# Rescheduling the per-engine program order of the software-pipelined heads loop (Pool, PE, ACT and DVE streams)

A Trainium2 kernel in raw Bass, reviewed for correctness before it was run.

## The reference

~~~python
import numpy as np
import jax
import jax.numpy as jnp
def _softmax(x, axis=-1):
    return jax.nn.softmax(x, axis=axis)
def _gelu(x):
    return jax.nn.gelu(x, approximate=True)
def _silu(x):
    return jax.nn.silu(x)
def _sigmoid(x):
    return jax.nn.sigmoid(x)
def _layernorm(x, axis=-1, eps=1e-05):
    m = jnp.mean(x, axis=axis, keepdims=True)
    v = jnp.var(x, axis=axis, keepdims=True)
    return (x - m) / jnp.sqrt(v + eps)
def _scatter_add(tgt, idx, src, axis=0):
    return tgt.at[idx].add(src)
def _segment_sum(src, seg, n):
    return jax.ops.segment_sum(src, seg, n)
kernel_name = 'mk_prb_d1_jaxref_r8_7717f1'
def setup_inputs(seed: int=0):
    np.random.seed(seed)
    _w = jnp.asarray
    def _L0_attn_setup():
        import jax, jax.numpy as jnp
        import numpy as np
        EPS_NORM = 1e-05
        EPS_L2 = 1e-06
        CHUNK = 128
        def _short_conv(x, w):
            K = w.shape[1]
            T = x.shape[1]
            xp = jnp.pad(x, ((0, 0), (K - 1, 0), (0, 0)))
            y = sum((xp[:, i:i + T, :] * w[:, i] for i in range(K)))
            return jax.nn.silu(y)
        def _l2norm(x):
            return x * jax.lax.rsqrt(jnp.sum(x * x, axis=-1, keepdims=True) + EPS_L2)
        def _kda_scan(q, k, v, gk, beta):
            B, T, H, Dk = q.shape
            Dv = v.shape[-1]
            NC = T // CHUNK
            def c4(x):
                return jnp.transpose(x.reshape(B, NC, CHUNK, H, x.shape[-1]), (1, 2, 0, 3, 4))
            qc, kc, vc, gc = (c4(q), c4(k), c4(v), c4(gk))
            bc = jnp.transpose(beta.reshape(B, NC, CHUNK, H), (1, 2, 0, 3))
            def step(S, inp):
                q_t, k_t, v_t, g_t, b_t = inp
                S = S * jnp.exp(g_t)[..., None]
                err = v_t - jnp.einsum('bhk,bhkv->bhv', k_t, S)
                S = S + b_t[..., None, None] * (k_t[..., None] * err[..., None, :])
                o_t = jnp.einsum('bhk,bhkv->bhv', q_t, S)
                return (S, o_t)
            @jax.checkpoint
            def chunk_fn(S, xs):
                return jax.lax.scan(step, S, xs)
            S0 = jnp.zeros((B, H, Dk, Dv), q.dtype)
            _, o = jax.lax.scan(chunk_fn, S0, (qc, kc, vc, gc, bc))
            return jnp.transpose(o.reshape(T, B, H, Dv), (1, 0, 2, 3))
        def _forward(hidden_states, q_w, k_w, v_w, q_conv_w, k_conv_w, v_conv_w, f_w1, f_w2, b_w, A_log, dt_bias, g_w1, g_w2, g_b2, o_norm_w, o_w):
            B, T, D = hidden_states.shape
            H = A_log.shape[0]
            Dv = o_norm_w.shape[0]
            Dk = q_w.shape[1] // H
            q = _short_conv(hidden_states @ q_w, q_conv_w).reshape(B, T, H, Dk)
            k = _short_conv(hidden_states @ k_w, k_conv_w).reshape(B, T, H, Dk)
            v = _short_conv(hidden_states @ v_w, v_conv_w).reshape(B, T, H, Dv)
            g = (hidden_states @ f_w1 @ f_w2).reshape(B, T, H, Dk)
            gk = -jnp.exp(A_log)[:, None] * jax.nn.softplus(g + dt_bias.reshape(H, Dk))
            beta = jax.nn.sigmoid(hidden_states @ b_w)
            q = _l2norm(q) * Dk ** (-0.5)
            k = _l2norm(k)
            o = _kda_scan(q, k, v, gk, beta)
            gate = (hidden_states @ g_w1 @ g_w2 + g_b2).reshape(B, T, H, Dv)
            o = o * jax.lax.rsqrt(jnp.mean(o * o, axis=-1, keepdims=True) + EPS_NORM) * o_norm_w
            o = o * jax.nn.sigmoid(gate)
            return o.reshape(B, T, H * Dv) @ o_w
        key = jax.random.key(seed)
        B, T, D = (2, 512, 256)
        H, Dk, Dv = (16, 128, 128)
        KD, VD = (H * Dk, H * Dv)
        Kc = 4
        ks = jax.random.split(key, 16)
        s = 0.02
        n = lambda kk, sh: jax.random.normal(kk, sh, jnp.float32) * s
        return dict(hidden_states=jax.random.normal(ks[0], (B, T, D), jnp.float32), q_w=n(ks[1], (D, KD)), k_w=n(ks[2], (D, KD)), v_w=n(ks[3], (D, VD)), q_conv_w=n(ks[4], (KD, Kc)), k_conv_w=n(ks[5], (KD, Kc)), v_conv_w=n(ks[6], (VD, Kc)), f_w1=n(ks[7], (D, Dv)), f_w2=n(ks[8], (Dv, KD)), b_w=n(ks[9], (D, H)), A_log=jnp.log(jax.random.uniform(ks[10], (H,), jnp.float32, 1.0, 16.0)), dt_bias=jnp.zeros((KD,), jnp.float32), g_w1=n(ks[11], (D, Dv)), g_w2=n(ks[12], (Dv, VD)), g_b2=jnp.zeros((VD,), jnp.float32), o_norm_w=jnp.ones((Dv,), jnp.float32), o_w=n(ks[13], (VD, D)))
    _L0_attn_in = _L0_attn_setup()
    def _L0_ffn_setup():
        import jax, jax.numpy as jnp
        import numpy as np
        HIDDEN = 256
        INTER = 1024
        SCALE = 64.0
        def fwht(x):
            orig_shape = x.shape
            n = orig_shape[-1]
            x = x.reshape(-1, n)
            h = 1
            while h < n:
                x = x.reshape(-1, n // (2 * h), 2, h)
                a, b = (x[:, :, 0, :], x[:, :, 1, :])
                x = jnp.stack([a + b, a - b], axis=2).reshape(-1, n)
                h *= 2
            return (x / jnp.sqrt(jnp.asarray(n, x.dtype))).reshape(orig_shape)
        key = jax.random.key(seed)
        ks = jax.random.split(key, 8)
        inp = jax.random.normal(ks[0], (4, 256, HIDDEN), dtype=jnp.float32)
        SU_ug = jnp.where(jax.random.bernoulli(ks[1], 0.5, (HIDDEN,)), 1.0, -1.0).astype(jnp.float32)
        SU_dp = jnp.where(jax.random.bernoulli(ks[2], 0.5, (INTER,)), 1.0, -1.0).astype(jnp.float32)
        Wscale_ug = jax.random.uniform(ks[3], (2 * INTER,), jnp.float32, 0.5, 1.5)
        Wscale_dp = jax.random.uniform(ks[4], (HIDDEN,), jnp.float32, 0.5, 1.5)
        W_up = jax.random.normal(ks[5], (INTER, HIDDEN), dtype=jnp.float32) * 0.02
        W_gate = jax.random.normal(ks[6], (INTER, HIDDEN), dtype=jnp.float32) * 0.02
        W_down = jax.random.normal(ks[7], (HIDDEN, INTER), dtype=jnp.float32) * 0.02
        return {'input': inp, 'SU_ug': SU_ug, 'SU_dp': SU_dp, 'Wscale_ug': Wscale_ug, 'Wscale_dp': Wscale_dp, 'W_up': W_up, 'W_gate': W_gate, 'W_down': W_down}
    _L0_ffn_in = _L0_ffn_setup()
    _d = {'L0_attn_hidden_states': _L0_attn_in['hidden_states'], 'L0_attn_q_w': _L0_attn_in['q_w'], 'L0_attn_k_w': _L0_attn_in['k_w'], 'L0_attn_v_w': _L0_attn_in['v_w'], 'L0_attn_q_conv_w': _L0_attn_in['q_conv_w'], 'L0_attn_k_conv_w': _L0_attn_in['k_conv_w'], 'L0_attn_v_conv_w': _L0_attn_in['v_conv_w'], 'L0_attn_f_w1': _L0_attn_in['f_w1'], 'L0_attn_f_w2': _L0_attn_in['f_w2'], 'L0_attn_b_w': _L0_attn_in['b_w'], 'L0_attn_A_log': _L0_attn_in['A_log'], 'L0_attn_dt_bias': _L0_attn_in['dt_bias'], 'L0_attn_g_w1': _L0_attn_in['g_w1'], 'L0_attn_g_w2': _L0_attn_in['g_w2'], 'L0_attn_g_b2': _L0_attn_in['g_b2'], 'L0_attn_o_norm_w': _L0_attn_in['o_norm_w'], 'L0_attn_o_w': _L0_attn_in['o_w'], 'L0_ffn_SU_ug': _L0_ffn_in['SU_ug'], 'L0_ffn_SU_dp': _L0_ffn_in['SU_dp'], 'L0_ffn_Wscale_ug': _L0_ffn_in['Wscale_ug'], 'L0_ffn_Wscale_dp': _L0_ffn_in['Wscale_dp'], 'L0_ffn_W_up': _L0_ffn_in['W_up'], 'L0_ffn_W_gate': _L0_ffn_in['W_gate'], 'L0_ffn_W_down': _L0_ffn_in['W_down']}
    _x0 = _d['L0_attn_hidden_states']
    _d['L0_attn_hidden_states'] = jax.random.normal(jax.random.fold_in(jax.random.key(seed), 1), (2, 512, 256), dtype=_x0.dtype)
    del _x0
    return _d
def reference(L0_attn_hidden_states, L0_attn_q_w, L0_attn_k_w, L0_attn_v_w, L0_attn_q_conv_w, L0_attn_k_conv_w, L0_attn_v_conv_w, L0_attn_f_w1, L0_attn_f_w2, L0_attn_b_w, L0_attn_A_log, L0_attn_dt_bias, L0_attn_g_w1, L0_attn_g_w2, L0_attn_g_b2, L0_attn_o_norm_w, L0_attn_o_w, L0_ffn_SU_ug, L0_ffn_SU_dp, L0_ffn_Wscale_ug, L0_ffn_Wscale_dp, L0_ffn_W_up, L0_ffn_W_gate, L0_ffn_W_down):
    def _L0_attn_ref(hidden_states, q_w, k_w, v_w, q_conv_w, k_conv_w, v_conv_w, f_w1, f_w2, b_w, A_log, dt_bias, g_w1, g_w2, g_b2, o_norm_w, o_w):
        import jax, jax.numpy as jnp
        import numpy as np
        EPS_NORM = 1e-05
        EPS_L2 = 1e-06
        CHUNK = 128
        def _short_conv(x, w):
            K = w.shape[1]
            T = x.shape[1]
            xp = jnp.pad(x, ((0, 0), (K - 1, 0), (0, 0)))
            y = sum((xp[:, i:i + T, :] * w[:, i] for i in range(K)))
            return jax.nn.silu(y)
        def _l2norm(x):
            return x * jax.lax.rsqrt(jnp.sum(x * x, axis=-1, keepdims=True) + EPS_L2)
        def _kda_scan(q, k, v, gk, beta):
            B, T, H, Dk = q.shape
            Dv = v.shape[-1]
            NC = T // CHUNK
            def c4(x):
                return jnp.transpose(x.reshape(B, NC, CHUNK, H, x.shape[-1]), (1, 2, 0, 3, 4))
            qc, kc, vc, gc = (c4(q), c4(k), c4(v), c4(gk))
            bc = jnp.transpose(beta.reshape(B, NC, CHUNK, H), (1, 2, 0, 3))
            def step(S, inp):
                q_t, k_t, v_t, g_t, b_t = inp
                S = S * jnp.exp(g_t)[..., None]
                err = v_t - jnp.einsum('bhk,bhkv->bhv', k_t, S)
                S = S + b_t[..., None, None] * (k_t[..., None] * err[..., None, :])
                o_t = jnp.einsum('bhk,bhkv->bhv', q_t, S)
                return (S, o_t)
            @jax.checkpoint
            def chunk_fn(S, xs):
                return jax.lax.scan(step, S, xs)
            S0 = jnp.zeros((B, H, Dk, Dv), q.dtype)
            _, o = jax.lax.scan(chunk_fn, S0, (qc, kc, vc, gc, bc))
            return jnp.transpose(o.reshape(T, B, H, Dv), (1, 0, 2, 3))
        def _forward(hidden_states, q_w, k_w, v_w, q_conv_w, k_conv_w, v_conv_w, f_w1, f_w2, b_w, A_log, dt_bias, g_w1, g_w2, g_b2, o_norm_w, o_w):
            B, T, D = hidden_states.shape
            H = A_log.shape[0]
            Dv = o_norm_w.shape[0]
            Dk = q_w.shape[1] // H
            q = _short_conv(hidden_states @ q_w, q_conv_w).reshape(B, T, H, Dk)
            k = _short_conv(hidden_states @ k_w, k_conv_w).reshape(B, T, H, Dk)
            v = _short_conv(hidden_states @ v_w, v_conv_w).reshape(B, T, H, Dv)
            g = (hidden_states @ f_w1 @ f_w2).reshape(B, T, H, Dk)
            gk = -jnp.exp(A_log)[:, None] * jax.nn.softplus(g + dt_bias.reshape(H, Dk))
            beta = jax.nn.sigmoid(hidden_states @ b_w)
            q = _l2norm(q) * Dk ** (-0.5)
            k = _l2norm(k)
            o = _kda_scan(q, k, v, gk, beta)
            gate = (hidden_states @ g_w1 @ g_w2 + g_b2).reshape(B, T, H, Dv)
            o = o * jax.lax.rsqrt(jnp.mean(o * o, axis=-1, keepdims=True) + EPS_NORM) * o_norm_w
            o = o * jax.nn.sigmoid(gate)
            return o.reshape(B, T, H * Dv) @ o_w
        return _forward(hidden_states, q_w, k_w, v_w, q_conv_w, k_conv_w, v_conv_w, f_w1, f_w2, b_w, A_log, dt_bias, g_w1, g_w2, g_b2, o_norm_w, o_w)
    def _L0_ffn_ref(input, SU_ug, SU_dp, Wscale_ug, Wscale_dp, W_up, W_gate, W_down):
        import jax, jax.numpy as jnp
        import numpy as np
        HIDDEN = 256
        INTER = 1024
        SCALE = 64.0
        def fwht(x):
            orig_shape = x.shape
            n = orig_shape[-1]
            x = x.reshape(-1, n)
            h = 1
            while h < n:
                x = x.reshape(-1, n // (2 * h), 2, h)
                a, b = (x[:, :, 0, :], x[:, :, 1, :])
                x = jnp.stack([a + b, a - b], axis=2).reshape(-1, n)
                h *= 2
            return (x / jnp.sqrt(jnp.asarray(n, x.dtype))).reshape(orig_shape)
        n = SU_ug.shape[0]
        x = input.reshape(-1, n)
        x = fwht(x * SU_ug) / SCALE
        x_up = x @ W_up.T * (Wscale_ug[:INTER] * SCALE)
        x_gate = x @ W_gate.T * (Wscale_ug[INTER:] * SCALE)
        x = jax.nn.silu(x_gate) * x_up
        x = fwht(x * SU_dp) / SCALE
        x = x @ W_down.T * (Wscale_dp * SCALE)
        return x.reshape(input.shape)
    x = L0_attn_hidden_states
    xn = _layernorm(x, axis=-1)
    x = x + _L0_attn_ref(xn, L0_attn_q_w, L0_attn_k_w, L0_attn_v_w, L0_attn_q_conv_w, L0_attn_k_conv_w, L0_attn_v_conv_w, L0_attn_f_w1, L0_attn_f_w2, L0_attn_b_w, L0_attn_A_log, L0_attn_dt_bias, L0_attn_g_w1, L0_attn_g_w2, L0_attn_g_b2, L0_attn_o_norm_w, L0_attn_o_w) + _L0_ffn_ref(xn, L0_ffn_SU_ug, L0_ffn_SU_dp, L0_ffn_Wscale_ug, L0_ffn_Wscale_dp, L0_ffn_W_up, L0_ffn_W_gate, L0_ffn_W_down)
    return x
_drawn_inputs = setup_inputs
def setup_inputs(seed=0):
    import zlib
    import numpy as np
    out = dict(_drawn_inputs(seed))
    spreads = {'L0_attn_dt_bias': (0.0, 2.0), 'L0_attn_g_b2': (0.0, 0.8), 'L0_attn_o_norm_w': (1.0, 0.6)}
    factors = {'L0_attn_q_w': 8.0,
     'L0_attn_k_w': 8.0,
     'L0_attn_v_w': 8.0,
     'L0_attn_q_conv_w': 8.0,
     'L0_attn_k_conv_w': 8.0,
     'L0_attn_v_conv_w': 8.0,
     'L0_attn_f_w1': 8.0,
     'L0_attn_f_w2': 8.0,
     'L0_attn_b_w': 8.0,
     'L0_attn_A_log': 8.0,
     'L0_attn_g_w1': 8.0,
     'L0_attn_g_w2': 8.0,
     'L0_attn_o_w': 8.0,
     'L0_ffn_Wscale_ug': 3.96,
     'L0_ffn_Wscale_dp': 5.509}
    for name, (base, spread) in spreads.items():
        noise = np.random.default_rng([zlib.crc32(name.encode()), seed]).standard_normal(out[name].shape)
        drawn = base * np.exp(spread * noise) if base else spread * noise
        out[name] = jnp.asarray(drawn.astype(out[name].dtype))
    for name, factor in factors.items():
        out[name] = (out[name] * factor).astype(out[name].dtype)
    return out
~~~

## The kernel before

This version passed the check below.

Parts that the change does not touch are left out, as marked.

~~~python
from contextlib import ExitStack
import numpy as np
import concourse.bass as bass
from concourse import mybir
F32 = mybir.dt.float32
U32 = mybir.dt.uint32
ALU = mybir.AluOpType
ACT = mybir.ActivationFunctionType
AX_X = mybir.AxisListType.X
P = 128
BATCH, SEQ, D = 2, 512, 256
HEADS = 16
TOK = BATCH * SEQ
NCH = TOK // P
CPB = SEQ // P
KT = D // P
INTER = 1024
FT = INTER // P
TAPS = 4
LEVELS = 7
LOW = 3
SUB = 1 << LOW
HIGH = LEVELS - LOW
C_MASK = 2 * P
C_SPREAD = C_MASK + 64 * LEVELS
C_BLOCK = C_SPREAD + SUB * P
C_STEP = C_BLOCK + P // SUB
CST_COLS = C_STEP + SUB
EPS_LN, EPS_L2, EPS_NORM = 1e-5, 1e-6, 1e-5
A_Q, A_K, A_F2, A_C = 0, KT * P, 2 * KT * P, 2 * KT * P + P
A_COLS = A_C + 16
B_V, B_G2, B_C = 0, KT * P, KT * P + P
B_COLS = B_C + 16
SUB_STEPS = 4 + 2 * (SUB - 1)
SC_PER_HEAD = LEVELS + 2
PJ_PREP, PJ_LEVEL, PJ_SCAN = 5, 3, 3
# ... lines 37 to 42 left out
def setup_block(nc, io, sb, ps, names):
    sem = {n: names.enter_context(nc.semaphore("setup_" + n)) for n in (
# ... lines 45 to 73 left out
    with nc.Block() as block:
# ... lines 75 to 88 left out
        def _(act):
            act.dma_start(ffc[:, 0:288], io["ffn_consts"]).then_inc(sem["ffn_const_loaded"], 16)
            act.dma_start(wd[0][:, :], io["w_down"]).then_inc(sem["down_loaded"], 16)
            for c in range(NCH):
                act.wait_ge(sem["xn_T"], c + 1)
                act.activation(xnT[:, :, c * P:(c + 1) * P],
                               ps[:, 512 * c:512 * c + 2 * P].rearrange("p (k t) -> p k t", k=KT),
                               ACT.Copy).then_inc(sem["xn_T_copied"], 1)
            for n, dst in enumerate((sb["f1T"], sb["g1T"])):
                act.wait_ge(sem["shared"], n + 1)
                act.activation(dst[:, :], ps[:, 1024 * n:1024 * n + 1024], ACT.Copy).then_inc(sem["shared_copied"], 1)
            act.wait_ge(sem["shared"], 3)
            act.activation(beta_tmp, ps[:, 2048:2176], ACT.Exp, scale=-1.0).then_inc(sem["beta_exp"], 1)
            for k in range(KT):
                act.wait_ge(sem["x_had"], k + 1)
                act.activation(x_had[:, k, :], ps[:, 1024 * k:1024 * (k + 1)], ACT.Copy).then_inc(sem["x_had_copied"], 1)
            act.wait_ge(sem["w_scaled"], 1)
            for f in range(FT):
# ... lines 107 to 109 left out
                act.activation(silu_t[f % 2][:, :], ps[:, 2048 * (f % 2):2048 * (f % 2) + 1024], ACT.Silu,
                               scale=wsc16[:, FT + f:FT + f + 1]).then_inc(sem["silu"], 1)
        @block.vector
        def _(dve):
# ... lines 114 to 229 left out
def heads_block(nc, io, sb, ps, names):
    def new(*ns):
        for n in ns:
            sem[n] = names.enter_context(nc.semaphore(n))
    sem = {}
    new("a_rows_loaded0", "a_rows_loaded1", "b_rows_loaded0", "b_rows_loaded1", "c_rows_loaded0", "c_rows_loaded1",
        "zeroed", "stored")
    new("q_proj", "k_proj", "v_proj", "gate_proj", "g_proj", "ssq_ready", "ssk_ready", "vT_ready", "oT_ready",
        "out_ready", "scores_ready", "spread_ready", "tt_ready", "x_ready", "r_prod", "p1_ready", "u_ready", "o_ready", "ds_ready")
    new("pj_free", "sc_free")
# ... lines 240 to 248 left out
    block_mask, step_mask = cst[:, C_BLOCK:C_BLOCK + P // SUB], cst[:, C_STEP:C_STEP + SUB]
    xnT, f1T, g1T, acc = sb["xnT"], sb["f1T"], sb["g1T"], sb["acc"]
    k_s, kq, aq, r_t, k_hat, vn, g_sig = (sb[n] for n in ("k", "kq", "aq", "r_t", "k_hat", "vn", "g_sig"))
    q_s, a_s, v_s, o_raw, oT = (sb[n] for n in ("q", "a", "v", "o_raw", "oT"))
    r_c = sb["r_c"][:, :].rearrange("p (c i) -> p c i", c=NCH)
# ... lines 254 to 256 left out
    state, rhs, u_s = sb["state"], sb["rhs"], sb["u"]
    wa, wb, wc = sb["wa"], sb["wb"], sb["wc"]
    tiny = sb["tiny"]
    nk = [tiny[:, 64 * n:64 * n + 8] for n in range(2)]
# ... lines 261 to 274 left out
    at_low = by_chunk(lv[:, 2 * HIGH * TOK:(2 * HIGH + 1) * TOK])
    raw = [lv[:, (2 * HIGH + 1 + n) * TOK:(2 * HIGH + 2 + n) * TOK] for n in range(2)]
    bc = lv[:, (2 * HIGH + 3) * TOK:(2 * HIGH + 3) * TOK + 512]
    bc_a = bc[:, 0:(SUB - 1) * NCH * (SUB + 1)].rearrange("p (m c i) -> p m c i", m=SUB - 1, c=NCH)
# ... lines 279 to 323 left out
    with nc.Block() as block:
        @block.sync
        def _(sp):
            def loads(i, b, m, s):
# ... lines 328 to 333 left out
                if b:
# ... lines 335 to 338 left out
                    wait(sp, sem["z_relu"], used)
                    sp.dma_start(wa[b[1]][:, :], io["rows_a"][at, :]).then_inc(sem[f"a_rows_loaded{b[1]}"], 16)
                if m:
                    at, used, after = ready_m
                    wait(sp, sem["gate_ready"], used)
                    wait(sp, sem["v_silu"], used)
                    sp.dma_start(wb[m[1]][:, :], io["rows_b"][at, :]).then_inc(sem[f"b_rows_loaded{m[1]}"], 16)
                    wait(sp, sem["v_proj"], after)
                    sp.dma_start(wc[m[1]][:, :], io["o_w"][at, :]).then_inc(sem[f"c_rows_loaded{m[1]}"], 16)
# ... lines 348 to 353 left out
        def _(pool):
# ... lines 355 to 358 left out
            def body(i, b, m, s):
# ... lines 360 to 367 left out
                def output_root():
                    pool.wait_ge(sem["norm_step"], 4 * num(s) + 3)
                    pool.tensor_tensor(rr, ms, inv_root, ALU.pow).then_inc(sem["norm_root"], 1)
                def first_scales():
                    h, p = num(m), m[1]
                    kk, qq = kq[p][:, 0:TOK], kq[p][:, TOK:2 * TOK]
                    wait(pool, sem["o_ready"], 4 * (h - 1))
                    wait(pool, sem["p1_ready"], 3 * (h - 1))
                    wait(pool, sem["k_silu"], h + 1)
                    wait(pool, sem["q_silu"], h + 1)
                    wait(pool, sem["a_ready"], h + 1)
                    pool.tensor_tensor(kk, k_s[p][:, :], a_s[:, :], ALU.mult).then_inc(sem["scaled"], 1)
                    pool.tensor_tensor(qq, q_s[:, :], a_s[:, :], ALU.mult).then_inc(sem["scaled"], 1)
                def scale(l):
                    h, p = num(m), m[1]
                    before = tot_at(l - 1).rearrange("p (n two) -> p n two", two=2)
                    n = TOK >> l
                    pool.wait_ge(sem["scores_ready"], SC_PER_HEAD * h + l + 1)
                    if l == 1:
                        pool.wait_ge(sem["k_sq"], h + 1)
                    pool.wait_ge(sem["scaled"], 23 * h + scaled_count(l - 1))
                    both = kq[p][:, :].rearrange("p (w n two s) -> p w n two s", w=2, two=2, s=1 << (l - 1))[:, :, :, 1, :]
                    pool.tensor_tensor(both, both, before[:, :, 0].unsqueeze(1).unsqueeze(3)
                                       .broadcast_to([P, 2, n, 1 << (l - 1)]), ALU.mult).then_inc(sem["scaled"], 1)
                    first = halves(k_s[p][:, :], l - 1, 0)
                    pool.tensor_tensor(first, first, before[:, :, 1].unsqueeze(2)
                                       .broadcast_to([P, n, 1 << (l - 1)]), ALU.mult).then_inc(sem["scaled"], 1)
                    if l == LEVELS:
                        wait(pool, sem["s_ready"], 5 * (h - 1))
                    after = totc[p] if l == LEVELS else tot_at(l)
                    pool.tensor_tensor(after, before[:, :, 0], before[:, :, 1], ALU.mult).then_inc(sem["scaled"], 1)
                def spread_blocks():
                    h, p = num(m), m[1]
                    wait(pool, sem["u_ready"], 4 * (h - 1))
                    pool.wait_ge(sem["sub_step"], SUB_STEPS * (h + 1))
                    nb = P // SUB
                    pool.tensor_tensor(r_t[p][:, :].rearrange("p (c n i) -> p c n i", c=NCH, n=nb),
                                       r_c.unsqueeze(2).broadcast_to([P, NCH, nb, SUB]),
                                       block_mask.unsqueeze(1).unsqueeze(3).broadcast_to([P, NCH, nb, SUB]),
                                       ALU.mult).then_inc(sem["r_spread"], 1)
                if m:
                    first_scales()
                    for l in (1, 2, 3, 4):
                        scale(l)
                if b:
                    query_root()
                if m:
                    spread_blocks()
                    scale(5)
                if b:
                    key_root()
                if m:
                    scale(6)
                    scale(7)
                if s:
                    output_root()
            iterations(pool, body)
        @block.tensor
        def _(pe):
            def body(i, b, m, s):
                use = [0]
                hb, hm, hs = (num(x) if x else None for x in (b, m, s))
                def take_pj():
                    wait(pe, sem["pj_free"], pj_before(i, use[0]))
                    use[0] += 1
                def project(w, src, kts, done):
                    take_pj()
                    for n in range(BATCH):
                        for k in range(kts):
                            last = pe.matmul(pj[:, SEQ * n:SEQ * (n + 1)], w[:, P * k:P * (k + 1)],
                                             src[:, k, SEQ * n:SEQ * (n + 1)] if kts > 1
                                             else src[:, SEQ * n:SEQ * (n + 1)],
                                             start=(k == 0), stop=(k == kts - 1))
                    last.then_inc(done, 1)
                def scores(l):
                    p = m[1]
                    if l < 0:
                        pe.wait_ge(sem["k_silu"], hm + 1)
                        pe.wait_ge(sem["q_silu"], hm + 1)
                    else:
                        pe.wait_ge(sem["scaled"], 23 * hm + scaled_count(l))
                    wait(pe, sem["sc_free"], SC_PER_HEAD * hm + l + 1)
                    for c in range(NCH):
                        if l < 0:
                            moving = q_s[:, c * P:(c + 1) * P]
                        else:
                            moving = kq[p][:, :].rearrange("p (w c i) -> p w c i", w=2, c=NCH)[:, :, c, :]\
                                .rearrange("p w (n two s) -> p w n two s", two=2, s=1 << l)[:, :, :, 1, :]
                        last = pe.matmul(sc[:, c * P:(c + 1) * P], k_s[p][:, c * P:(c + 1) * P], moving,
                                         start=True, stop=True)
                    last.then_inc(sem["scores_ready"], 1)
                def spread():
                    pe.wait_ge(sem["atc_ready"], hm + 1)
                    pe.wait_ge(sem["c_ready"], hm + 1)
                    wait(pe, sem["xb_ready"], HIGH * hm)
# ... lines 463 to 471 left out
                def turn_t(l):
# ... lines 473 to 482 left out
                    last.then_inc(sem["tt_ready"], 1)
                def x_product(l):
                    n = l - LOW
                    pe.wait_ge(sem["at_ready"], HIGH * hm + n + 1)
# ... lines 487 to 533 left out
                        last = pe.matmul(seq_b[:, n * P:(n + 1) * P], aq[p][:, cc * P:(cc + 1) * P],
                                         u_s[:, n * P:(n + 1) * P], start=True, stop=(c == 0))
                        if c > 0:
                            last = pe.matmul(seq_b[:, n * P:(n + 1) * P], kq[p][:, TOK + cc * P:TOK + (cc + 1) * P],
                                             state[c % 2][:, n * P:(n + 1) * P], start=False, stop=True)
                    last.then_inc(sem["o_ready"], 1)
                def sums_of_squares(squared, done):
                    take_pj()
                    pe.wait_ge(squared, hb + 1)
                    for c in range(NCH):
                        last = pe.matmul(pj[:, c:c + 1], d[3][:, c * P:(c + 1) * P], sb["ones"][:, 0:1],
                                         start=True, stop=True)
                    last.then_inc(done, 1)
                def turn(src, dst, done):
                    for c in range(NCH):
                        last = pe.transpose(dst[:, c * P:(c + 1) * P], src[:, c * P:(c + 1) * P], ident)
                    last.then_inc(done, 1)
                def turn_v():
                    take_pj()
                    pe.wait_ge(sem["v_silu"], hm + 1)
                    turn(v_s, pj, sem["vT_ready"])
                def turn_o():
                    take_pj()
                    pe.wait_ge(sem["on_ready"], hs + 1)
                    turn(o_raw, pj, sem["oT_ready"])
                def turn_keys():
                    pe.wait_ge(sem["scaled"], 23 * (hm + 1))
                    pe.wait_ge(sem["sc_free"], SC_PER_HEAD * hm + LEVELS + 1)
                    turn(k_s[m[1]], sc, sem["scores_ready"])
                def out_product(half):
                    p = s[1]
                    take_pj()
                    if half == 0:
                        pe.wait_ge(sem["ot_gated"], hs + 1)
                        pe.wait_ge(sem[f"c_rows_loaded{p}"], 16 * (s[0] + 1))
                    for c in range(4):
                        cc = 4 * half + c
                        last = pe.matmul(pj[:, D * c:D * (c + 1)], oT[:, cc * P:(cc + 1) * P], wc[p][:, :],
                                         start=True, stop=True)
                    last.then_inc(sem["out_ready"], 1)
                if m:
                    scores(-1)
                    scores(0)
                if s:
                    scan_u(0)
                if b:
                    pe.wait_ge(sem[f"a_rows_loaded{b[1]}"], 16 * (b[0] + 1))
                    project(wa[b[1]][:, A_Q:], xnT, KT, sem["q_proj"])
                if m:
                    scores(1)
                if s:
                    scan_out(0)
                if b:
                    project(wa[b[1]][:, A_K:], xnT, KT, sem["k_proj"])
                if m:
                    scores(2)
                if s:
                    scan_state(1)
                if m:
                    pe.wait_ge(sem[f"b_rows_loaded{m[1]}"], 16 * (m[0] + 1))
                    project(wb[m[1]][:, B_V:], xnT, KT, sem["v_proj"])
                    spread()
                if s:
                    scan_u(1)
                if m:
                    scores(3)
                    project(wb[m[1]][:, B_G2:], g1T, 1, sem["gate_proj"])
                if s:
                    scan_out(1)
                if b:
                    sums_of_squares(sem["q_sq"], sem["ssq_ready"])
                if m:
                    scores(4)
                if s:
                    scan_state(2)
                if b:
                    sums_of_squares(sem["k_sq"], sem["ssk_ready"])
                if s:
                    scan_u(2)
                if m:
                    scores(5)
                if b:
                    project(wa[b[1]][:, A_F2:], f1T, 1, sem["g_proj"])
                if s:
                    scan_out(2)
                if m:
                    turn_t(3)
                    scores(6)
                if s:
                    scan_state(3)
                if m:
                    x_product(3)
                if s:
                    scan_u(3)
                if m:
                    turn_v()
                    r_product(3)
                if s:
                    scan_out(3)
                if m:
                    turn_t(4)
                    x_product(4)
                    r_product(4)
                    turn_keys()
                    turn_t(5)
                    x_product(5)
                if s:
                    turn_o()
                if m:
                    r_product(5)
                if s:
                    out_product(0)
                if m:
                    turn_t(6)
                    x_product(6)
                if s:
                    out_product(1)
                if m:
                    r_product(6)
            iterations(pe, body)
        @block.scalar
        def _(act):
            def body(i, b, m, s):
                hb, hm, hs = (num(x) if x else None for x in (b, m, s))
                def out_of_pj(name, dst, w, buf, h):
                    act.wait_ge(sem[name + "_proj"], h + 1)
                    act.activation(dst[:, :], pj, ACT.Copy, scale=w).then_inc(sem[name + "_tap0"], 1)
                    act.activation(buf, pj, ACT.Copy).then_inc(sem[name + "_raw"], 1)
                    act.wait_ge(sem[name + "_raw"], h + 1)
                    act.sem_inc(sem["pj_free"], 1)
                def q_out():
                    wait(act, sem["scaled"], 23 * (hb - 1) + 2)
                    wait(act, sem["scores_ready"], SC_PER_HEAD * (hb - 1) + 1)
                    wait(act, sem["q_sq"], hb)
                    wait(act, sem["v_taps"], 3 * (hb - 1))
                    act.wait_ge(sem[f"a_rows_loaded{b[1]}"], 16 * (b[0] + 1))
                    out_of_pj("q", q_s, wa[b[1]][:, A_C + 3:A_C + 4], raw[0], hb)
                def k_out():
                    wait(act, sem["scores_ready"], SC_PER_HEAD * (hb - 1))
                    wait(act, sem["k_taps"], 3 * hb)
                    out_of_pj("k", k_s[b[1]], wa[b[1]][:, A_C + 7:A_C + 8], raw[1], hb)
                def v_out():
                    wait(act, sem["vT_ready"], hm)
                    act.wait_ge(sem[f"b_rows_loaded{m[1]}"], 16 * (m[0] + 1))
                    wait(act, sem["q_taps"], 3 * (hm + 2) if b else 3 * (hm + 1))
                    out_of_pj("v", v_s, wb[m[1]][:, B_C + 3:B_C + 4], raw[0], hm)
                def silu(name, buf, h):
                    act.wait_ge(sem[name + "_taps"], 3 * (h + 1))
                    act.activation(buf[:, :], buf[:, :], ACT.Silu).then_inc(sem[name + "_silu"], 1)
                def square(src, done, silued, free):
                    act.wait_ge(silued, hb + 1)
                    wait(act, *free)
                    act.activation(d[3][:, :], src[:, :], ACT.Square).then_inc(done, 1)
                def gate():
                    act.wait_ge(sem["gate_proj"], hm + 1)
                    act.activation(half_gb, wb[m[1]][:, B_C + 4:B_C + 5], ACT.Copy, scale=0.5)\
                       .then_inc(sem["gate_tanh"], 1)
                    act.wait_ge(sem["gate_tanh"], 2 * hm + 1)
                    wait(act, sem["ot_gated"], hm - 1)
                    act.activation(g_sig[m[1]][:, :], pj, ACT.Tanh, bias=half_gb, scale=0.5)\
                       .then_inc(sem["gate_tanh"], 1)
                    act.wait_ge(sem["gate_tanh"], 2 * hm + 2)
                    act.sem_inc(sem["pj_free"], 1)
                def decay_abs():
                    act.wait_ge(sem["g_proj"], hb + 1)
                    wait(act, sem["z_step"], 3 * hb)
                    act.activation(d[0][:, :], pj, ACT.Abs, bias=wa[b[1]][:, A_C + 8:A_C + 9])\
                       .then_inc(sem["z_abs"], 1)
                def decay_exp():
                    wait(act, sem["a_ready"], hb)
                    act.activation(a_scale, wa[b[1]][:, A_C + 9:A_C + 10], ACT.Exp).then_inc(sem["a_scale"], 1)
                    act.wait_ge(sem["z_abs"], hb + 1)
                    act.activation(d[1][:, :], d[0][:, :], ACT.Exp, scale=-1.0).then_inc(sem["z_exp"], 1)
                def decay_ln():
                    act.wait_ge(sem["z_w"], hb + 1)
                    act.wait_ge(sem["ssk_ready"], hb + 1)
                    act.activation(d[3][:, :], d[0][:, :], ACT.Ln).then_inc(sem["z_ln"], 1)
                def decay_out():
                    act.wait_ge(sem["z_step"], 3 * hb + 3)
                    wait(act, sem["scaled"], 23 * (hb - 1) + scaled_count(1))
                    act.wait_ge(sem["a_scale"], hb + 1)
                    act.activation(a_s[:, :], d[1][:, :], ACT.Exp, scale=a_scale).then_inc(sem["a_ready"], 1)
                def u_out(c):
                    act.wait_ge(sem["u_ready"], 4 * hs + c + 1)
# ... lines 718 to 724 left out
                    act.activation(o_raw[:, :].rearrange("p (b c v) -> p b c v", b=BATCH, c=CPB)[:, :, c, :],
                                   seq_b.rearrange("p (b v) -> p b v", b=BATCH), ACT.Copy)\
                       .then_inc(sem["o_copied"], 1)
                def o_square():
                    act.wait_ge(sem["o_copied"], 4 * hs + 4)
                    wait(act, sem["out_ready"], 2 * hs)
                    act.activation(oT[:, :], o_raw[:, :], ACT.Square).then_inc(sem["o_sq"], 1)
                def spread_out():
                    act.wait_ge(sem["spread_ready"], hm + 1)
                    wait(act, sem["sub_step"], SUB_STEPS * hm)
                    act.activation(bc, x_p, ACT.Copy).then_inc(sem["bc_ready"], 1)
                def t_out(l):
                    act.wait_ge(sem["tt_ready"], HIGH * hm + l - LOW + 1)
                    wait(act, sem["x_ready"], HIGH * hm + l - LOW)
                    act.activation(packed(t_c.rearrange("p (c i) -> p c i", c=NCH), l),
                                   chunk_halves(by_chunk(tt_p), l, 0), ACT.Copy).then_inc(sem["tc_ready"], 1)
                def x_out(l):
                    act.wait_ge(sem["x_ready"], HIGH * hm + l - LOW + 1)
                    if isinstance(hm, int) and hm == 0 and l == LOW:
                        act.wait_ge(sem["zeroed"], 2 * HIGH + 1)
                    wait(act, sem["r_prod"], HIGH * (hm - 1) + l - LOW + 1)
                    act.activation(chunk_halves(x_b[l], l, 0),
                                   packed(x_p.rearrange("p (c i) -> p c i", c=NCH), l), ACT.Copy)\
                       .then_inc(sem["xb_ready"], 1)
                def keys_out():
                    act.wait_ge(sem["scores_ready"], SC_PER_HEAD * (hm + 1))
                    wait(act, sem["ds_ready"], 3 * (hm - 1))
                    act.activation(k_hat[m[1]][:, :], sc, ACT.Copy).then_inc(sem["khat_ready"], 1)
                    act.wait_ge(sem["khat_ready"], hm + 1)
                    act.sem_inc(sem["sc_free"], 1)
                if s:
                    u_out(0)
                if b:
                    q_out()
                if s:
                    o_out(0)
                if b:
                    k_out()
                    silu("q", q_s, hb)
                    square(q_s, sem["q_sq"], sem["q_silu"], (sem["z_step"], 3 * hb))
                if m:
                    v_out()
                    spread_out()
                if s:
                    u_out(1)
                if b:
                    silu("k", k_s[b[1]], hb)
                if m:
                    gate()
                if s:
                    o_out(1)
                if b:
                    square(k_s[b[1]], sem["k_sq"], sem["k_silu"], (sem["ssq_ready"], hb + 1))
                if s:
                    u_out(2)
                if m:
                    silu("v", v_s, hm)
                if b:
                    decay_abs()
                if s:
                    o_out(2)
                if m:
                    t_out(3)
                    x_out(3)
                if s:
                    u_out(3)
                if b:
                    decay_exp()
                if s:
                    o_out(3)
                    o_square()
                if m:
                    t_out(4)
                    x_out(4)
                if b:
                    decay_ln()
                if m:
                    t_out(5)
                    x_out(5)
                    keys_out()
                if b:
                    decay_out()
                if m:
                    t_out(6)
                    x_out(6)
            iterations(act, body)
        @block.vector
        def _(dve):
            def body(i, b, m, s):
                hb, hm, hs = (num(x) if x else None for x in (b, m, s))
                def conv(name, dst, src, w, at, h, ns):
                    for n in ns:
                        if n == 1:
# ... lines 818 to 833 left out
                def diagonal():
# ... lines 835 to 840 left out
                    dve.sem_inc(sem["sc_free"], 1)
                def level_masks(l):
                    p = m[1]
                    mask = masks[l].unsqueeze(1).broadcast_to([P, NCH, 64])
# ... lines 845 to 871 left out
                def substitute(ns):
# ... lines 873 to 888 left out
                    for n in ns:
# ... lines 890 to 895 left out
                        dve.tensor_tensor(r_c[:, :, n + 1:], r_c[:, :, n + 1:], sub_tmp[:, :, n + 1:], ALU.subtract)\
                           .then_inc(sem["sub_step"], 1)
                def update_r(l):
                    dve.wait_ge(sem["r_prod"], HIGH * hm + l - LOW + 1)
                    r = chunk_halves(by_chunk(r_t[m[1]][:, :]), l, 1)
                    dve.tensor_tensor(r, r, packed(ru_p.rearrange("p (c i) -> p c i", c=NCH), l),
                                      ALU.subtract).then_inc(sem["r_updated"], 1)
                def right_side(c):
                    dve.wait_ge(sem["p1_ready"], 3 * hs + c)
                    wait(dve, sem["u_ready"], 4 * hs + c)
# ... lines 906 to 942 left out
                def relu_of_z():
                    dve.wait_ge(sem["z_abs"], hb + 1)
                    dve.tensor_scalar(d[2][:, :], pj, wa[b[1]][:, A_C + 8:A_C + 9], 0.0, ALU.add, ALU.max)\
                       .then_inc(sem["z_relu"], 1)
                    dve.wait_ge(sem["z_relu"], hb + 1)
# ... lines 948 to 961 left out
                    dve.wait_ge(sem["vT_ready"], hm + 1)
                    dve.wait_ge(sem["nk_root"], hm + 1)
                    wait(dve, sem["rhs_ready"], 3 * (hm - 1))
                    wait(dve, sem["u_ready"], 4 * (hm - 1))
                    dve.tensor_tensor(by_chunk(vn[m[1]][:, :]), by_chunk(pj), each(nk[m[1]]), ALU.mult)\
                       .then_inc(sem["vn_ready"], 1)
                    dve.wait_ge(sem["vn_ready"], hm + 1)
                    dve.sem_inc(sem["pj_free"], 1)
                def norm_sums():
                    dve.wait_ge(sem["o_sq"], hs + 1)
                    dve.tensor_reduce(sso, by_chunk(oT[:, :]), AX_X, ALU.add).then_inc(sem["norm_step"], 1)
                    dve.wait_ge(sem["norm_step"], 4 * hs + 1)
                    dve.wait_ge(sem["rq_ready"], 2 * hs + 2)
                    wait(dve, sem["norm_root"], hs)
                    dve.tensor_tensor(ms, sso, rq2[s[1]], ALU.mult).then_inc(sem["norm_step"], 1)
                    dve.wait_ge(sem["norm_step"], 4 * hs + 2)
                    dve.tensor_scalar(ms, ms, EPS_NORM, None, ALU.add).then_inc(sem["norm_step"], 1)
                def normalize():
                    dve.wait_ge(sem["norm_root"], hs + 1)
                    dve.tensor_tensor(rs, rr, rqd[s[1]], ALU.mult).then_inc(sem["norm_step"], 1)
                    dve.wait_ge(sem["norm_step"], 4 * hs + 4)
                    dve.tensor_tensor(by_chunk(o_raw[:, :]), by_chunk(o_raw[:, :]), each(rs), ALU.mult)\
                       .then_inc(sem["on_ready"], 1)
                def gated():
                    dve.wait_ge(sem["oT_ready"], hs + 1)
                    dve.wait_ge(sem["gate_ready"], hs + 1)
                    dve.tensor_tensor(oT[:, :], pj, g_sig[s[1]][:, :], ALU.mult).then_inc(sem["ot_gated"], 1)
                    dve.wait_ge(sem["ot_gated"], hs + 1)
                    dve.sem_inc(sem["pj_free"], 1)
                def add_out(half):
                    dve.wait_ge(sem["out_ready"], 2 * hs + half + 1)
                    part = acc[:, 4 * half:4 * half + 4, :]
                    dve.tensor_tensor(part, part, pj.rearrange("p (c d) -> p c d", c=4), ALU.add)\
                       .then_inc(sem["acc_added"], 1)
                    dve.wait_ge(sem["acc_added"], 2 * hs + half + 1)
                    dve.sem_inc(sem["pj_free"], 1)
                if m:
                    query_factors()
                    diagonal()
                    level_masks(0)
                if b:
                    conv("q", q_s, raw[0], wa[b[1]], A_C, hb, (1, 2))
                if m:
                    level_masks(1)
                if s:
                    next_state(0)
                if b:
                    conv("q", q_s, raw[0], wa[b[1]], A_C, hb, (3,))
                    conv("k", k_s[b[1]], raw[1], wa[b[1]], A_C + 4, hb, (1,))
                if m:
                    level_masks(2)
                    gather_low()
                if s:
                    right_side(1)
                if b:
                    conv("k", k_s[b[1]], raw[1], wa[b[1]], A_C + 4, hb, (2, 3))
                if m:
                    conv("v", v_s, raw[0], wb[m[1]], B_C, hm, (1,))
                    substitute((0, 1))
                    level_masks(3)
                if s:
                    next_state(1)
                if m:
                    substitute((2, 3, 4, 5, 6))
                    conv("v", v_s, raw[0], wb[m[1]], B_C, hm, (2,))
                if b:
                    query_sums()
                if m:
                    level_masks(4)
                if s:
                    right_side(2)
                if b:
                    key_sums()
                if m:
                    conv("v", v_s, raw[0], wb[m[1]], B_C, hm, (3,))
                    gate()
                    level_masks(5)
                if b:
                    relu_of_z()
                if s:
                    next_state(2)
                if m:
                    level_masks(6)
                if s:
                    right_side(3)
                if m:
                    scaled_v()
                    update_r(3)
                if b:
                    one_plus_x()
                if s:
                    norm_sums()
                if m:
                    update_r(4)
                if s:
                    normalize()
                if b:
                    minus_softplus()
                if s:
                    gated()
                if m:
                    update_r(5)
                if s:
                    add_out(0)
                    add_out(1)
                if m:
                    update_r(6)
            iterations(dve, body)
def build(nc, io):
    with ExitStack() as ctx:
        def buf(name, cols):
            return ctx.enter_context(nc.sbuf_tensor(name, [P, cols], F32))
        def pair(name, cols):
            return [buf(f"{name}{n}", cols) for n in range(2)]
        sb = {
            "xnT": ctx.enter_context(nc.sbuf_tensor("xnT", [P, KT, TOK], F32)),
            "acc": ctx.enter_context(nc.sbuf_tensor("acc", [P, NCH, D], F32)),
            "f1T": buf("f1T", TOK), "g1T": buf("g1T", TOK),
            "lv": buf("level_matrices", 14 * TOK),
            "k": pair("k", TOK), "kq": pair("kq", 2 * TOK), "aq": pair("aq", TOK), "r_t": pair("r_t", TOK),
            "k_hat": pair("k_hat", TOK), "vn": pair("vn", TOK), "g_sig": pair("g_sig", TOK),
            "q": buf("q", TOK), "a": buf("a", TOK), "v": buf("v", TOK),
            "r_c": buf("r_c", NCH * SUB), "sub_tmp": buf("sub_tmp", NCH * SUB), "atc": buf("atc", NCH * (SUB + 1)),
            "o_raw": buf("o_raw", TOK), "oT": buf("oT", TOK),
            "d": [buf(f"d{n}", TOK) for n in range(4)],
            "state": pair("state", BATCH * P), "rhs": buf("rhs", BATCH * P), "u": buf("u", BATCH * P),
            "wa": pair("wa", A_COLS), "wb": pair("wb", B_COLS), "wc": pair("wc", D),
            "cst": buf("cst", CST_COLS), "beta": buf("beta", P), "hw": buf("hw", 1),
            "ones": buf("ones", 2), "tiny": buf("tiny", 178), "powers": buf("powers", 2 * NCH),
        }
        ps = ctx.enter_context(nc.psum_tensor("ps", [P, 4096], F32))
        fills_set = ctx.enter_context(nc.semaphore("fills_set"))
# ... lines 1094 to 1114 left out
def kernel(**inputs):
# ... lines 1116 to 1150 left out
    for name, v in arrays.items():
        v = np.ascontiguousarray(v)
        feed["in_" + name] = v
        io[name] = nc.dram_tensor("in_" + name, v.shape, F32, kind="ExternalInput").ap()
    io["out"] = nc.dram_tensor("out", [TOK, D], F32, kind="ExternalOutput").ap()
# ... lines 1156 to 1159 left out
~~~

## The change

The heads loop overlaps three stages: preparation of one head, the level products of the previous head, and the chunk scan of the head before that. This version keeps every instruction and semaphore and only moves calls within the four engine streams. Score products move behind projections and scan steps, so PE has work while Pool and DVE finish a level. The triangular-inverse chain and the key transpose are issued earlier relative to side work such as `turn_v` and `scaled_v`, and Pool runs five levels before its first root.

~~~diff
--- before.py
+++ after.py
@@ -406,19 +406,18 @@
                                        block_mask.unsqueeze(1).unsqueeze(3).broadcast_to([P, NCH, nb, SUB]),
                                        ALU.mult).then_inc(sem["r_spread"], 1)
                 if m:
                     first_scales()
-                    for l in (1, 2, 3, 4):
+                    for l in (1, 2, 3, 4, 5):
                         scale(l)
+                    spread_blocks()
                 if b:
                     query_root()
                 if m:
-                    spread_blocks()
-                    scale(5)
+                    scale(6)
                 if b:
                     key_root()
                 if m:
-                    scale(6)
                     scale(7)
                 if s:
                     output_root()
             iterations(pool, body)
@@ -572,33 +571,33 @@
                                          start=True, stop=True)
                     last.then_inc(sem["out_ready"], 1)
                 if m:
                     scores(-1)
-                    scores(0)
                 if s:
                     scan_u(0)
                 if b:
                     pe.wait_ge(sem[f"a_rows_loaded{b[1]}"], 16 * (b[0] + 1))
                     project(wa[b[1]][:, A_Q:], xnT, KT, sem["q_proj"])
                 if m:
+                    scores(0)
+                if s:
+                    scan_out(0)
+                if b:
+                    project(wa[b[1]][:, A_K:], xnT, KT, sem["k_proj"])
+                if m:
                     scores(1)
-                if s:
-                    scan_out(0)
-                if b:
-                    project(wa[b[1]][:, A_K:], xnT, KT, sem["k_proj"])
-                if m:
-                    scores(2)
                 if s:
                     scan_state(1)
                 if m:
                     pe.wait_ge(sem[f"b_rows_loaded{m[1]}"], 16 * (m[0] + 1))
                     project(wb[m[1]][:, B_V:], xnT, KT, sem["v_proj"])
+                    scores(2)
+                if s:
+                    scan_u(1)
+                if m:
+                    project(wb[m[1]][:, B_G2:], g1T, 1, sem["gate_proj"])
+                    scores(3)
                     spread()
-                if s:
-                    scan_u(1)
-                if m:
-                    scores(3)
-                    project(wb[m[1]][:, B_G2:], g1T, 1, sem["gate_proj"])
                 if s:
                     scan_out(1)
                 if b:
                     sums_of_squares(sem["q_sq"], sem["ssq_ready"])
@@ -625,22 +624,22 @@
                     x_product(3)
                 if s:
                     scan_u(3)
                 if m:
+                    r_product(3)
+                if s:
+                    scan_out(3)
+                if m:
+                    turn_t(4)
                     turn_v()
-                    r_product(3)
-                if s:
-                    scan_out(3)
-                if m:
-                    turn_t(4)
                     x_product(4)
+                    turn_keys()
                     r_product(4)
-                    turn_keys()
                     turn_t(5)
+                if s:
+                    turn_o()
+                if m:
                     x_product(5)
-                if s:
-                    turn_o()
-                if m:
                     r_product(5)
                 if s:
                     out_product(0)
                 if m:
@@ -763,15 +762,15 @@
                     silu("q", q_s, hb)
                     square(q_s, sem["q_sq"], sem["q_silu"], (sem["z_step"], 3 * hb))
                 if m:
                     v_out()
+                if s:
+                    u_out(1)
+                if b:
+                    silu("k", k_s[b[1]], hb)
+                if m:
+                    gate()
                     spread_out()
-                if s:
-                    u_out(1)
-                if b:
-                    silu("k", k_s[b[1]], hb)
-                if m:
-                    gate()
                 if s:
                     o_out(1)
                 if b:
                     square(k_s[b[1]], sem["k_sq"], sem["k_silu"], (sem["ssq_ready"], hb + 1))
@@ -1000,26 +999,29 @@
                     diagonal()
                     level_masks(0)
                 if b:
                     conv("q", q_s, raw[0], wa[b[1]], A_C, hb, (1, 2))
+                if s:
+                    next_state(0)
+                if b:
+                    conv("q", q_s, raw[0], wa[b[1]], A_C, hb, (3,))
                 if m:
                     level_masks(1)
-                if s:
-                    next_state(0)
-                if b:
-                    conv("q", q_s, raw[0], wa[b[1]], A_C, hb, (3,))
+                if b:
                     conv("k", k_s[b[1]], raw[1], wa[b[1]], A_C + 4, hb, (1,))
+                if s:
+                    right_side(1)
+                if b:
+                    conv("k", k_s[b[1]], raw[1], wa[b[1]], A_C + 4, hb, (2,))
                 if m:
                     level_masks(2)
                     gather_low()
-                if s:
-                    right_side(1)
-                if b:
-                    conv("k", k_s[b[1]], raw[1], wa[b[1]], A_C + 4, hb, (2, 3))
-                if m:
+                if b:
+                    conv("k", k_s[b[1]], raw[1], wa[b[1]], A_C + 4, hb, (3,))
+                if m:
+                    level_masks(3)
                     conv("v", v_s, raw[0], wb[m[1]], B_C, hm, (1,))
                     substitute((0, 1))
-                    level_masks(3)
                 if s:
                     next_state(1)
                 if m:
                     substitute((2, 3, 4, 5, 6))
@@ -1044,10 +1046,10 @@
                     level_masks(6)
                 if s:
                     right_side(3)
                 if m:
+                    update_r(3)
                     scaled_v()
-                    update_r(3)
                 if b:
                     one_plus_x()
                 if s:
                     norm_sums()
~~~

## The check

The check is the build for the chip, then a run in the instruction-level simulator with its race detector on. The run must end, and the outputs must be finite and agree with the reference within bounds. The ways it can end:

A. it passes
B. a data race: two accesses to the same memory (SBUF, PSUM or DRAM) that nothing orders, a PSUM bank conflict among them
C. a semaphore race: a wait that different increments can meet, or an increment or clear that is not ordered with a wait and can change what the wait sees
D. deadlock or hang: instructions wait on each other for ever, whether the build finds the cycle, the simulator stops, or the run times out
E. NaN or inf turns up in an output or on the way
F. wrong values: finite, but they differ from the reference by more than the check allows
G. a read of memory that was never written or still holds another tile's data, or an access out of bounds
H. the build refuses the kernel: no space, an operand or instruction that the hardware rules do not allow, or a check of the builder such as low-precision accumulation
I. the chip stops the program with an error

## The review, before the run

No arithmetic, shape, buffer or semaphore target changes. The realistic failures are a cycle between in-order engines, a count that assumed the old order, or an ordering that existed only through an older neighbour.

**Counted semaphores**
- `pj_free`: PE takes `pj` in the order q, k, v, gate, ssq, ssk, g, vT, oT, out0, out1 both before and after. That is 5+3+3 per full iteration, so `pj_before(i, use[0])` still names the right release. Moving `turn_v` behind `turn_t(4)` leaves it eighth, ahead of `turn_o`.
- `scores_ready` and `sc_free`: levels -1..6, then `turn_keys`, nine per head. `level_masks` order is unchanged. `turn_keys` waits for `SC_PER_HEAD * hm + LEVELS + 1`, which is 9hm+8, and `level_masks(6)` supplies it.
- `scaled`: 2 + 3·7 = 23, same order. `spread_blocks` increments only `r_spread`, so moving it shifts no count.
- `k_taps`: taps (2, 3) become (2,) and (3,). The q and v calls already split taps this way.

**Deadlock, walked through a full b+m+s iteration**
- Start: `scores(-1)` → `diagonal`; `scan_u(0)` → `u_out(0)`; q projection → `q_out`; `scores(0)` → `level_masks(0)`; `scan_out(0)`. `next_state(0)` now precedes `level_masks(1)`. Its input comes from `scan_out(0)`, which PE issues before `scores(1)`. No cycle.
- Middle: `right_side(1)` needs `scan_state(1)`, which is ahead of `scores(2)` on PE. The gate projection now precedes `scores(3)` and so waits for `v_out`. That needs q tap 3, which DVE issues before `level_masks(1)`.
- `silu("k")` now precedes `spread_out` and needs k tap 3. DVE issues that tap after `gather_low` and before `level_masks(3)`. `spread` needs `gather_low` and `scores(3)`; `scores(3)` needs mask 2. `substitute((0, 1))` then waits for `spread_out`, with mask 3 already satisfied.
- Pool: `scale(5)` needs `scores(4)`, which needs mask 3, `scale(4)` and the released gate buffer. None needs `query_root`. `spread_blocks` then needs the complete substitution, and `query_sums` needs `ssq_ready`.
- Tail: `r_product(3)` → `update_r(3)` → `turn_t(4)` → `turn_v` → `scaled_v`. DVE's swap matches PE's.
- `turn_keys` before `r_product(4)` needs `scale(7)`, hence `scores(6)` and `key_root`, both earlier.
- `turn_o` before `x_product(5)` needs `normalize`, which needs `update_r(4)` and Pool's `output_root`. `r_product(4)` precedes `turn_o`. No cycle.
- Fill and drain iterations remove nodes from this acyclic order.

**Reuse**
- `q_s`: `q_out` waits for the first two scales and `scores(-1)` explicitly.
- `raw[0]`: the `v_taps` and `q_taps` waits remain.
- `x_p`: `spread` waits for `xb_ready` at `HIGH * hm`. `spread_out` finishes before `x_product(3)` through `bc_ready`, `sub_step`, `r_spread` and `turn_t(3)`.
- `bc`: guarded by `SUB_STEPS * hm`.
- `a_s`, `k_hat`, `vn`, `r_t`, `totc`, `g_sig`: guarded by count waits inside the functions that write them.
- `update_r(3)` ahead of `scaled_v` touches `r_t` and `ru_p` only, while `scaled_v` touches `pj` and `vn`. `vn` is still written before `update_r(4)`.
- PSUM banks: `pj` and `sc` alternate strictly. The order of transpose, x product, r product and update is unchanged, so aliasing among their regions is no less safe. The Trainium skill's PSUM page makes any two engines on one bank and quadrant a collision, so the order within each region matters more than addresses.

**Least trusted place**
`scan_u(0)` used to follow `scores(0)`, whose `sc_free` wait ordered PE after the previous iteration's `update_r(6)`. It now follows only `scores(-1)`. Its own waits are not shown. The drain iteration with only the scan stage already ran `scan_u(0)` without any `scores` call and passed, so the wait must be inside the function. The same argument covers the other scan calls, whose relative order is unchanged.

Numerics, dtypes and initialisation are untouched.

Chances: A 0.86, B 0.05, C 0.01, D 0.04, E 0.005, F 0.02, G 0.005, H 0.005, I 0.005.
Forecast: A

## The result

The version passed the check.

## An earlier try

An earlier version of this change deadlocked:

~~~text
DeadlockException: Deadlock detected!
simulate(): machine quiescent with 7 timeline(s) still parked — deadlock:
  core 0 I-1235: parked on SemWait { wait: SyncWait { sync_type: semaphore, id: 197, ant_name: Some("r_updated"), wait_mode: sem_ge_imm, wait_value: Some(1), wait_reg: None }, receive_overhead_ns: 12 }
  core 0 I-3413: parked on SemWait { wait: SyncWait { sync_type: semaphore, id: 154, ant_name: Some("tt_ready"), wait_mode: sem_ge_imm, wait_value: Some(2), wait_reg: None }, receive_overhead_ns: 4 }
  core 0 I-4332: parked on SemWait { wait: SyncWait { sync_type: semaphore, id: 149, ant_name: Some("vT_ready"), wait_mode: sem_ge_imm, wait_value: Some(1), wait_reg: None }, receive_overhead_ns: 11 }
  core 0 I-492: parked on SemWait { wait: SyncWait { sync_type: semaphore, id: 144, ant_name: Some("v_proj"), wait_mode: sem_ge_imm, wait_value: Some(2), wait_reg: None }, receive_overhead_ns: 0 }
  core 0 I-654: parked on SemWait { wait: SyncWait { sync_type: semaphore, id: 178, ant_name: Some("a_ready"), wait_mode: sem_ge_imm, wait_value: Some(2), wait_reg: None }, receive_overhead_ns: 35 }
[cut]
~~~

From that version to this one:

~~~diff
--- before.py
+++ after.py
@@ -1041,20 +1041,20 @@
                 if b:
                     relu_of_z()
                 if s:
                     next_state(2)
                 if m:
                     level_masks(6)
                 if s:
                     right_side(3)
                 if m:
+                    update_r(3)
                     scaled_v()
-                    update_r(3)
                 if b:
                     one_plus_x()
                 if s:
                     norm_sums()
                 if m:
                     update_r(4)
                 if s:
                     normalize()
                 if b:
~~~

## Which parts matter

Each of these was run through the same check:

- the change without its part at lines 410 to 416 (from `for l in (1, 2, 3, 4):`) of the kernel before: deadlocked ("DeadlockException: Deadlock detected! / simulate(): machine quiescent with 5 timeline(s) still parked — deadlock: /   core 0 I-1168: parked on SemWait { wait: SyncWait { sync_type: semaphore, id: 213, ant_name: Some("scaled"), wait_mode: sem_ge_imm, wait_value: Some(20), wait_reg: None }, receive_overhead_ns: 12 }")
- the change without its part at lines 420 to 583 (from `scale(6)`) of the kernel before: failed with a data race ("RaceCondition: Single-core race (core 0) / WRITE(kq0) without proper synchronization with prior op READ(kq0) which is PE instruction #235, but this WRITE is only synchronized with PE instructions through #230. / Prior Instruction I-1145 :  PE Matmult wait:S[sc_free]>=2 out=[dt.float32@ps_set+1024:[[4096, 128], [1, 128]]] in=[dt.float32@kq0_set+2:[[2048, 128], [1024, 2], [4, 32], [1, 2]], dt.float32@k0_set:[[1024, 128], [1, 128]]] start_tensor_calc=True stop_tensor_calc=True tile_size=(128, 128) tile_position=(0, 0) ")
- the change without its part at lines 589 to 600 (from `scores(2)`) of the kernel before: deadlocked ("DeadlockException: Deadlock detected! / simulate(): machine quiescent with 7 timeline(s) still parked — deadlock: /   core 0 I-1104: parked on SemWait { wait: SyncWait { sync_type: semaphore, id: 213, ant_name: Some("scaled"), wait_mode: sem_ge_imm, wait_value: Some(8), wait_reg: None }, receive_overhead_ns: 12 }")

## Why

**The decisive place is the tail of the level stage.** On PE the new order is `r_product(3)`, `scan_out(3)`, `turn_t(4)`, `turn_v()`. On DVE it is `update_r(3)`, then `scaled_v()`. `update_r(3)` waits for `r_prod`, which `r_product(3)` supplies before `turn_t(4)`. `scaled_v` waits for `sem["vT_ready"], hm + 1`, which `turn_v` supplies later. Both engines therefore go round in the same order.

The earlier try differed only in having `scaled_v()` before `update_r(3)`. On PE, the waiter `turn_t(4)` stood before the holder `turn_v`. On DVE, the waiter `scaled_v` stood before the holder `update_r(3)`. Each blocked what the other needed.

Three of the printed parked waits fit head 0. `vT_ready` ≥ 1 is `hm + 1`. `tt_ready` ≥ 2 is `HIGH * hm + l - LOW + 1` with l = 4, so `t_out(4)` was still waiting for `turn_t(4)`. The `r_updated` ≥ 1 wait must stand on PE between `r_product(3)` and the end of `turn_t(4)`. Its line is among those left out, and the message does not print its engine.

The kernel before had `turn_v` ahead of `r_product(3)`, so its DVE order was consistent too. Moving `turn_v` is what made the DVE swap necessary.

**Each score and each scale must be issued exactly once.** `scores` and `scale` use absolute counts: nine `scores_ready` per head, the ninth from `turn_keys`, and 2 + 3l of `scaled` through level l. The three runs with a part left out all break this, because a call removed in one part is put back in another.

- Without lines 410 to 416, the new `scale(6)` is gone, while its removal at line 420 stays. `scaled` stops at 17 for the head. `scores(6)` needs 2 + 3·6 = 20, the printed value.
- Without lines 589 to 600, `scores(1)` is missing: line 583 has become `scores(0)` and line 589 is still `scores(2)`. That waits for `scaled` ≥ 8. `scale(2)` would supply it, but needs three `scores_ready` and gets two.
- Without lines 420 to 583, PE runs `scores(1)` twice and Pool runs `scale(6)` twice. The printed read of `kq0` has inner step 4 and run 2, the l = 1 pattern, and `sc_free` ≥ 2 is l + 1. `scale(2)` is released by the first `scores(1)` and writes the same halves. The numbers fit: #230 as the last matmul of the first `scores(1)`, four matmuls of the k projection, then #235 opening the second.

These runs show how strict the counts are. They do not show that any one move is needed for correctness.

**The shared `pj` buffer.** The order of takers is unchanged: q, k, v, gate, two sums of squares, g, vT, oT, two output halves. `wait(pe, sem["pj_free"], pj_before(i, use[0]))` goes by position. The body of `pj_before` is left out, but a count of all earlier releases does not depend on which taker came first. What a swap of two takers would put at risk is the match with the order of their consumers on ACT and DVE (not run).

**`turn_o` ahead of `x_product(5)`.** It waits for `on_ready`, from `normalize`. That follows `update_r(4)` on DVE, and `r_product(4)` precedes `turn_o` on PE. `normalize` also needs `output_root`, after `scale(7)` on Pool, whose scores PE issued long before. Putting `turn_o` before `r_product(4)` would close a cycle: `normalize` behind `update_r(4)`, and that behind `r_product(4)` (not run).

**Not settled.** The waits inside `scan_u` and the products are wholly or partly left out. The clean run shows that the race detector found them sufficient, not which line does it. No run isolates the moves of `spread_out`, `level_masks(3)`, `turn_keys` or the taps.

## On a chip

A simulator pass does not show that no two engines ever meet in one PSUM bank and quadrant on silicon, where the Trainium skill's "PSUM — Partial Sum Buffer" page says the chip raises an error and colliding reads return wrong data. The skill's "VectorE: DVE Perf Modes" page also names a trn2 deadlock under dense semaphore increments from several engines, and this kernel attaches one to most of the Pool, ACT and DVE instructions shown. No chip run is shown.

## The review in hindsight

The forecast was right. The step that decided it is the line "`r_product(3)` → `update_r(3)` → `turn_t(4)` → `turn_v` → `scaled_v`. DVE's swap matches PE's." That is exactly the swap whose absence deadlocked the earlier try. The `turn_o` step, with "`r_product(4)` precedes `turn_o`", was the other cycle worth closing, and it was closed from the printed order.

One flaw is in the ranking. The review gave least trust to `scan_u(0)`, but the tail swap left less room: exchanging two adjacent DVE calls is enough to hang the kernel. The edge from `update_r(3)` to `turn_t(4)` was asserted without a printed wait behind it; the deadlock message has since supplied the `r_updated` wait.

The review checked `scaled` and `scores_ready` by order and total, and that was the right check, since each run with a part left out failed on a missing or repeated call.

The argument for `scan_u(0)`, that an iteration with only the scan stage has no `scores` call to lean on, fits the clean run. The lines that would prove it are left out.

## What to carry to other kernels

When calls move within in-order engine streams, write the moved pairs of both engines side by side and check that each waiter comes after the work its holder needs. Moving a producer behind another wait on one engine can force a matching swap on the consumer's engine. With absolute semaphore counts, check that every numbered step is still issued exactly once: here a missing step deadlocked and a repeated one raced. A part of a reorder that fails when left out may only have dropped or doubled a call, so reconstruct the variant before drawing a conclusion about order.
